# A change to a kernel

A Trainium2 kernel in raw Bass. Each change is traced through the code before it is run; then its result is given, and at the end why.

## The inputs

From the reference program:

~~~python
kernel_name = 'mk_gnn_preln_d4_gnn_r8_7be420'
~~~

The reference program's inputs, by name, type and shape:

~~~text
x: float32 [12500, 64]
src: int32 [200000]
dst: int32 [200000]
L0_gnn_W1: float32 [128, 128]
L0_gnn_b1: float32 [128]
L0_gnn_W2: float32 [128, 64]
L0_gnn_b2: float32 [64]
L1_gnn_W1_root: float32 [64, 64]
L1_gnn_W1_rel: float32 [64, 64]
L1_gnn_b1: float32 [64]
L1_gnn_W2_root: float32 [64, 64]
L1_gnn_W2_rel: float32 [64, 64]
L1_gnn_b2: float32 [64]
L2_gnn_W_src: float32 [64, 64]
L2_gnn_b_src: float32 [64]
L2_gnn_W_dst: float32 [64, 64]
L2_gnn_b_dst: float32 [64]
L3_gnn_W1: float32 [64, 64]
L3_gnn_W2: float32 [64, 64]
L3_gnn_W3: float32 [64, 64]
L3_gnn_W4: float32 [64, 1]
~~~

## The kernel

This version passes the check below. Parts that the changes do not touch are left out, as marked.

~~~python
import concourse.bass as bass
from concourse import mybir
from contextlib import ExitStack
F32 = mybir.dt.float32
BF16 = mybir.dt.bfloat16
I32 = mybir.dt.int32
ALU = mybir.AluOpType
ACT = mybir.ActivationFunctionType
AX = mybir.AxisListType
P = 128
N = 12500
D = 64
# ... lines 13 to 15 left out
BUFS = 4
# ... lines 17 to 21 left out
NODE_COLS = (N + P - 1) // P
NODES = P * NODE_COLS
LAST_NODES = N - (NODE_COLS - 1) * P
NO_NODE = P * P - 1
CHUNK = 7
CHUNK_PAIRS = NODE_COLS // (2 * CHUNK)
DIGIT_BITS = 7
TILES = EDGES // P
# ... lines 30 to 37 left out
        self.eng, self.sem, self.before, self.n = eng, sem, 0, 0
# ... lines 39 to 45 left out
        self.before, self.n = self.done + i * steps, 0
    def end_loop(self, rounds, steps):
        assert self.n == steps, (self.n, steps)
        self.before, self.n = self.done + rounds * steps, 0
# ... lines 50 to 52 left out
    def sb(self, name, shape, dtype):
        return self.ctx.enter_context(self.nc.sbuf_tensor(self.prefix + name, shape, dtype))
    def ps(self, name, shape, dtype):
        return self.ctx.enter_context(self.nc.psum_tensor(self.prefix + name, shape, dtype))
    def sem(self, name):
        if not self.sems:
            self.ctx.callback(self.clear)
        self.sems.append(self.nc.alloc_semaphore(self.prefix + name))
        return self.sems[-1]
# ... lines 62 to 64 left out
def part_wait(eng):
    eng.nop(nofuse=True)
def wait_if(eng, sem, value):
    if not (isinstance(value, int) and value <= 0):
        eng.wait_ge(sem, value)
# ... lines 70 to 75 left out
    return bass.IndirectOffsetOnAxis(ap=ap, axis=0)
# ... lines 77 to 82 left out
        self.ident = s.sb("ident", [P, P], F32)
        self.ident_b = s.sb("ident_b", [P, P], BF16)
        self.up_to = s.sb("up_to", [P, P], F32)
        self.before = s.sb("before", [P, P], F32)
        self.after = s.sb("after", [P, P], F32)
# ... lines 88 to 91 left out
        self.count = s.sb(f"count_{side}", [P, NODE_COLS], F32)
# ... lines 93 to 114 left out
        self.directed = s.sb("directed", [2 * D, D], F32)
# ... lines 116 to 120 left out
        self.steps = s.sb("steps", [2 * D, D], F32)
        self.degree_row = s.sb("degree_row", [P, D], F32)
# ... lines 123 to 150 left out
def load_edges(nc, cst, name, raw, keys, others, key_rows):
    with ExitStack() as ctx:
# ... lines 153 to 160 left out
        turned_done, read_done, rows_stored, link_sem = s.sem("turned"), s.sem("read"), s.sem("stored"), s.sem("link")
# ... lines 162 to 190 left out
        def _(pe):
            for k in range(2):
# ... lines 193 to 195 left out
                for b in range(BLOCKS):
                    g = P if b < BLOCKS - 1 else LAST_TILES
                    last = nc.tensor.transpose(turned[:, b, 0:g], tiles_f[k][0:g, b, :], cst.ident[0:g, 0:g])
                last.then_inc(turned_done, 1)
# ... lines 200 to 225 left out
def count_edges(nc, cst, low, high, o):
    with ExitStack() as ctx:
# ... lines 228 to 234 left out
        rounds = TILES // (2 * GROUP)
        @block.vector
        def _(dve):
            nc.vector.memset(zero_b[:, :], 0.0).then_inc(zeroed, 1)
            def round_(i):
                for b in range(2):
                    wait_if(dve, hot_free, i * 2 + b - 1)
                    at = bass.ds((i * 2 + b) * GROUP, GROUP)
                    one_hot(nc, cst, one_low[:, b, :, :], low[:, at], P)
                    one_hot(nc, cst, one_high[:, b, :, :], high[:, at], NODE_COLS).then_inc(hot_ready, 1)
# ... lines 245 to 248 left out
        def _(pe):
            pe.wait_ge(zeroed, 1)
            nc.tensor.matmul(counted[:, :], zero_b[:, :], zero_b[:, 0:NODE_COLS], start=True, stop=False)
            def round_(i):
                for b in range(2):
                    pe.wait_ge(hot_ready, i * 2 + b + 1)
                    for u in range(GROUP):
                        last = nc.tensor.matmul(counted[:, :], one_low[:, b, u, :], one_high[:, b, u, :],
                                                start=False, stop=False)
                    last.then_inc(hot_free, 1)
            run_rounds(pe, rounds, round_)
            nc.tensor.matmul(counted[:, :], zero_b[:, :], zero_b[:, 0:NODE_COLS], start=False, stop=True).then_inc(sums_done, 1)
def place_nodes(nc, cst, name, o):
    with ExitStack() as ctx:
# ... lines 263 to 273 left out
        def _(pe):
            nc.tensor.matmul(within[:, :], cst.up_to[:, :], o.count[:, :], start=True, stop=True)
            nc.tensor.matmul(totals[:, :], cst.ones[:, :], o.count[:, :], start=True, stop=True).then_inc(prefix_done, 1)
# ... lines 277 to 281 left out
        def _(dve):
            link = Link(dve, link_sem)
            nc.vector.tensor_scalar(o.inv_root[:, :], o.count[:, :], 1.0, None, ALU.max).then_inc(degree_ready, 1)
# ... lines 285 to 301 left out
def sort_edges(nc, cst, name, raw, nodes, key_rows, sorted_edges, fills=(), states=()):
    with ExitStack() as ctx:
# ... lines 304 to 323 left out
        turned_done, low_t_ready, table_ready = s.sem("turned"), s.sem("low_t_ready"), s.sem("table")
# ... lines 325 to 328 left out
        rounds = TILES // (2 * GROUP)
        block = ctx.enter_context(nc.Block())
        @block.sync
        def _(sp):
            flat = key_rows.rearrange("(a e) -> a e", a=1)
            sp.wait_ge(zeroed, 1)
            def round_(i):
                for b in range(2):
                    wait_if(sp, keys_free, i * 2 + b - 1)
                    piece = flat[:, bass.ds((i * 2 + b) * (GROUP * P), GROUP * P)]
                    sp.dma_start(keys[:, b, :, :].rearrange("p g e -> p (g e)"),
                                 piece.to_broadcast([P, GROUP * P])).then_inc(keys_in[b], 16)
# ... lines 341 to 347 left out
            wait_if(sp, filled, 16 * (len(fills) * rounds * 2 + len(states)))
        @block.gpsimd
        def _(pool):
            pool.memset(zeros[:, :], 0.0).then_inc(zeroed, 1)
            pool.iota(place_i[:, :], pattern=[[P, TILES]], base=0, channel_multiplier=0).then_inc(iota_done, 1)
            def round_(i):
                for b in range(2):
                    pool.wait_ge(target_ready, i * 2 + b + 1)
                    part_wait(pool)
# ... lines 357 to 360 left out
            for b in range(2):
                pool.wait_ge(scattered[b], 16 * GROUP * rounds)
        @block.vector
        def _(dve):
# ... lines 365 to 378 left out
            steps = 2
            def round_(i):
                link.iteration(i, steps)
                for b in range(2):
                    group = i * 2 + b
                    at = bass.ds(group * GROUP, GROUP)
# ... lines 385 to 408 left out
                    part_wait(dve)
                    nc.vector.tensor_copy(payload[:, b, :, :], raw.payload[:, at, :])
                    nc.vector.tensor_tensor(target[:, b, :], rank[:, b, :], base[:, b, :], ALU.add).then_inc(target_ready, 1)
# ... lines 412 to 414 left out
        def _(act):
            nc.scalar.copy(place[:, 0, :], nodes.start[:, :]).then_inc(table_ready, 1)
            act.wait_ge(turned_done, 1)
            nc.scalar.copy(low_t[:, 0, :, :], turned[:, 0:GROUP, :]).then_inc(low_t_ready, 1)
            def round_(i):
                for b in range(2):
                    group = i * 2 + b
                    for u in range(GROUP):
                        v = b * GROUP + u
                        act.wait_ge(table_counted, group * GROUP + u + 1)
                        nc.scalar.copy(place[:, (v + 1) % 2, :], table).then_inc(table_ready, 1)
                        if u == TURN_AT and not (isinstance(i, int) and i == rounds - 1 and b == 1):
                            act.wait_ge(turned_done, group + 2)
                            nc.scalar.copy(low_t[:, 1 - b, :, :], turned[:, 0:GROUP, :]).then_inc(low_t_ready, 1)
            run_rounds(act, rounds, round_)
        @block.tensor
        def _(pe):
            def turn(b):
                for u in range(GROUP):
                    last = nc.tensor.transpose(turned[:, u, :], one_low[:, b, u, :], cst.ident_b[:, :])
                last.then_inc(turned_done, 1)
# ... lines 436 to 438 left out
            def round_(i):
                for b in range(2):
                    group = i * 2 + b
                    pe.wait_ge(low_t_ready, group + 1)
                    for u in range(GROUP):
                        v = b * GROUP + u
                        t = group * GROUP + u
                        pe.wait_ge(table_ready, t + 1)
# ... lines 447 to 458 left out
def edge_order(nc, cst, name, order, keys=None, others=None, sorted_edges=None, unsorted=None):
    from_sort = sorted_edges is not None
    with ExitStack() as ctx:
# ... lines 462 to 484 left out
        def _(sp):
# ... lines 486 to 491 left out
            for ends, at in ((keys, key_i), (others, other_i)):
                sp.dma_start(at[0:P - 1, :], ends[0:cut].rearrange("(p t) -> p t", p=P - 1)).then_inc(loaded, 16)
# ... lines 494 to 496 left out
        def _(dve):
# ... lines 498 to 522 left out
            nc.vector.tensor_copy(first_of[:, :], key[:, 0:1].to_broadcast([P, P])).then_inc(firsts_ready, 1)
# ... lines 524 to 533 left out
            nc.vector.tensor_tensor(drops[:, 0:1], drops[:, 0:1], drops[:, 1:2], ALU.add).then_inc(drops_ready, 1)
# ... lines 535 to 537 left out
        def _(pe):
            pe.wait_ge(firsts_ready, 1)
            nc.tensor.matmul(first_rows, first_of[:, :], cst.ident[:, :], start=True, stop=True).then_inc(firsts_turned, 1)
# ... lines 541 to 543 left out
def prepare_weights(nc, cst, w, args):
    (W1, b1, W2, b2, W1_root, W1_rel, g_b1, W2_root, W2_rel, g_b2, W_src, b_src, W_dst, b_dst,
     s_W1, s_W2, s_W3, s_W4) = args
    with ExitStack() as ctx:
# ... lines 548 to 564 left out
        def wide(v, n):
# ... lines 566 to 574 left out
        def _(pe):
            pe.wait_ge(loaded, 16 * len(loads))
            for n in range(4):
                last = nc.tensor.transpose(turned[:, n, 0:D], sides[n][:, :], cst.ident[0:D, 0:D])
            last.then_inc(turned_done, 1)
# ... lines 580 to 582 left out
        def _(dve):
            link = Link(dve, link_sem)
            dve.wait_ge(loaded, 16 * len(loads))
            link(nc.vector.tensor_scalar(w.directed[:, :], w.directed[:, :], 0.5, None, ALU.mult))
            link(nc.vector.tensor_scalar(bias2[:, :, :], bias2[:, :, :], 0.5, None, ALU.mult))
            link(nc.vector.tensor_tensor(w.directed_bias[:, :], bias2[:, 0, :], bias2[:, 1, :], ALU.add))
            link(nc.vector.tensor_scalar(w4[:, :], w4[:, :], 0.0, None, ALU.max))
            link(nc.vector.tensor_copy(w4_wide[:, :], w4[:, 0:1].to_broadcast([D, P])))
            dve.wait_ge(turned_done, 1)
            for n, to in enumerate((w.conv[0], w.conv[1], w.steps)):
# ... lines 593 to 595 left out
            link(nc.vector.tensor_copy(w.degree_row[:, :], v_ps[:, :]))
def normalise(nc, link, act_part, out, x, t):
    wide = [P, CHUNK, D]
    part_wait(link.eng)
    link(nc.vector.reduce_sum(t.mean[:, :], x, AX.X))
    link(nc.vector.tensor_scalar(t.mean[:, :], t.mean[:, :], 1.0 / D, None, ALU.mult))
    link(nc.vector.tensor_tensor(t.centred[:, :, :], x, t.mean[:, :].unsqueeze(2).to_broadcast(wide), ALU.subtract))
    link(nc.vector.tensor_tensor(t.squares[:, :, :], t.centred[:, :, :], t.centred[:, :, :], ALU.mult))
    part_wait(link.eng)
    act_part(nc.vector.reduce_sum(t.var[:, :], t.squares[:, :, :], AX.X))
    link(nc.vector.reciprocal(t.std[:, :], t.std[:, :]))
    link(nc.vector.scalar_tensor_tensor(out=out, in0=t.centred[:, :, :], scalar=0.0,
                                        in1=t.std[:, :].unsqueeze(2).to_broadcast(wide), op0=ALU.max, op1=ALU.mult))
# ... lines 609 to 618 left out
def fill_starts(nc, cst, order, nodes, target_table, fill):
    with ExitStack() as ctx:
# ... lines 621 to 631 left out
        def _(dve):
            def round_(j):
                for b in range(2):
                    wait_if(dve, scattered[b], j * (16 * CHUNK))
                    part_wait(dve)
                    nc.vector.tensor_copy(starts[:, b, :], nodes.start_row[:, bass.ds((j * 2 + b) * CHUNK, CHUNK)]).then_inc(starts_ready, 1)
            run_rounds(dve, CHUNK_PAIRS, round_)
        @block.gpsimd
        def _(pool):
            pool.wait_ge(loaded, 16)
            for chunk in range(NODE_COLS // CHUNK):
                b = chunk % 2
                pool.wait_ge(starts_ready, chunk + 1)
                for c in range(CHUNK):
                    pool.indirect_dma_start(out=fill[:, :], out_offset=rows(starts[:, b, c:c + 1]),
                                            in_=ends[:, chunk * CHUNK + c, :], in_offset=None, bounds_check=EDGES - 1,
# ... lines 648 to 651 left out
def first_layer_tables(nc, cst, w, order, nodes, x, x_sb, source_table, target_table, fill):
    with ExitStack() as ctx:
# ... lines 654 to 656 left out
        h_t = s.sb("h_t", [D, CHUNK, P], F32)
# ... lines 658 to 663 left out
        var_ready, std_ready, h_ready, turned_done = s.sem("var"), s.sem("std"), s.sem("h"), s.sem("turned")
        h_t_ready, products_done, ends_ready = s.sem("h_t"), s.sem("products"), s.sem("ends")
        stored, scattered, first_in, first_out = s.sem("stored"), s.sem("scattered"), s.sem("first_in"), s.sem("first_out")
# ... lines 667 to 669 left out
        def _(pool):
            pool.memset(x_sb[:, last_col, :], 0.0).then_inc(padded, 1)
            def round_(j):
                for b in range(2):
                    pool.wait_ge(ends_ready, j * 2 + b + 1)
                    part_wait(pool)
# ... lines 676 to 681 left out
            pool.wait_ge(stored, 16 * NODE_COLS // CHUNK * 2)
            start_partitions(pool, order, target_table, fill, firsts, first_in, first_out)
        @block.sync
        def _(sp):
# ... lines 686 to 688 left out
            def round_(j):
                for b in range(2):
                    sp.wait_ge(ends_ready, j * 2 + b + 1)
                    for table, half in ((target_table, 0), (source_table, 1)):
                        sp.dma_start(table.rearrange("(p c) f -> p c f", p=P)[:, bass.ds((j * 2 + b) * CHUNK, CHUNK), :],
                                     ends[:, b, :, half * H:half * H + H]).then_inc(stored, 16)
            run_rounds(sp, CHUNK_PAIRS, round_)
            sp.wait_ge(stored, 16 * NODE_COLS // CHUNK * 2)
        @block.scalar
        def _(act):
            def root(chunk):
                act.wait_ge(var_ready, chunk + 1)
                nc.scalar.activation(t.std[:, :], t.var[:, :], ACT.Sqrt, bias=cst.eps[:, 0:1], scale=1.0 / D).then_inc(std_ready, 1)
            root(0)
            def round_(j):
                for b in range(2):
                    act.wait_ge(turned_done, j * 2 + b + 1)
                    nc.scalar.copy(h_t[:, :, :], turned[:, 0:CHUNK, :]).then_inc(h_t_ready, 1)
                    if not (isinstance(j, int) and j == CHUNK_PAIRS - 1 and b == 1):
# ... lines 708 to 710 left out
        def _(pe):
            def round_(j):
                for b in range(2):
                    pe.wait_ge(h_ready, j * 2 + b + 1)
                    part_wait(pe)
                    for c in range(CHUNK):
                        last = nc.tensor.transpose(turned[:, c, :], h[:, b, c, :], cst.ident[:, :])
                    last.then_inc(turned_done, 1)
                    pe.wait_ge(h_t_ready, j * 2 + b + 1)
                    wait_if(pe, ends_ready, j * 2 + b)
                    for c in range(CHUNK):
                        last = nc.tensor.matmul(products[:, c, :], h_t[:, c, :], w.edge_in[:, :], start=True, stop=True)
                    last.then_inc(products_done, 1)
            run_rounds(pe, CHUNK_PAIRS, round_)
        @block.vector
        def _(dve):
            link = Link(dve, link_sem)
            def hidden(j, b):
                chunk = j * 2 + b
                at = bass.ds(chunk * CHUNK, CHUNK)
                def act_part(ins):
                    ins.then_inc(var_ready, 1)
                    dve.wait_ge(std_ready, chunk + 1)
                normalise(nc, link, act_part, h[:, b, :, :], x_sb[:, at, :], t)
                nc.vector.tensor_tensor(x_sb[:, at, :], x_sb[:, at, :], h[:, b, :, :], ALU.add).then_inc(h_ready, 1)
# ... lines 736 to 738 left out
            def round_(j):
                link.iteration(j, 2 * 6)
                for b in range(2):
                    chunk = j * 2 + b
                    if not (isinstance(j, int) and j == CHUNK_PAIRS - 1 and b == 1):
                        hidden(j + b, 1 - b)
                    dve.wait_ge(products_done, chunk + 1)
                    wait_if(dve, stored, j * (16 * 2 * 2))
                    wait_if(dve, scattered, j * (16 * 2 * CHUNK))
                    part_wait(dve)
                    nc.vector.tensor_copy(ends[:, b, :, 0:H], products[:, 0:CHUNK, 0:H])
                    nc.vector.tensor_copy(starts[:, b, :], nodes.start_row[:, bass.ds(chunk * CHUNK, CHUNK)])
                    nc.vector.tensor_tensor(ends[:, b, :, H:2 * H], products[:, 0:CHUNK, H:2 * H],
                                            w.edge_bias[:, :].unsqueeze(1).to_broadcast([P, CHUNK, H]),
                                            ALU.add).then_inc(ends_ready, 1)
            run_rounds(dve, CHUNK_PAIRS, round_)
def sum_mlp_over_edges(nc, cst, name, order, table, state, fill, count=None):
    with ExitStack() as ctx:
# ... lines 757 to 764 left out
        stored = [s.sem(f"stored{b}") for b in range(BUFS)]
# ... lines 766 to 768 left out
        if count is not None:
            low, high, counted_nodes = count
# ... lines 771 to 777 left out
        def past_end(i, b, ahead):
            return isinstance(i, int) and i == ROUNDS - 1 and b + ahead >= BUFS
        @block.sync
        def _(sp):
            def load_ends(group, b):
                sp.dma_start(ends[:, b % 2, :, :].rearrange("p u f -> p (u f)"),
                             fill_v[:, bass.ds(group * (GROUP * H), GROUP * H)]).then_inc(ends_in[b % 2], 16)
# ... lines 785 to 788 left out
            def round_(i):
                for b in range(BUFS):
# ... lines 791 to 795 left out
                    sp.dma_start(state_v[:, bass.ds(group * (GROUP * H), GROUP * H)],
                                 got[:, b, :, :].rearrange("p u f -> p (u f)")).then_inc(stored[b], 16)
            run_rounds(sp, ROUNDS, round_)
            for b in range(BUFS):
                sp.wait_ge(stored[b], 16 * ROUNDS)
        @block.gpsimd
        def _(pool):
            gather_groups(pool, table, got, idx, idx_ready, stored, gathered)
            add_carry(pool, order, state, carry_sb, carry_ready, stored, carry_added)
        @block.scalar
        def _(act):
            def stage(group, b):
                nc.scalar.copy(idx[:, b % BUFS, :], order.gather_rows[:, bass.ds(group * GROUP, GROUP)]).then_inc(idx_ready, 1)
# ... lines 809 to 824 left out
        def _(dve):
            def fill_step(first, b, u):
                before = ends[:, b % 2, u - 1, :] if u else ends[:, 1 - b % 2, GROUP - 1, :]
                wait_if(dve, ends_step, first + u)
                nc.vector.scalar_tensor_tensor(
                    out=ends[:, b % 2, u, :], in0=before, scalar=order.same[:, bass.ds(first + u, 1)],
                    in1=ends[:, b % 2, u, :], op0=ALU.mult, op1=ALU.add).then_inc(ends_step, 1)
            def sum_step(first, b, u):
                before = got[:, b, u - 1, :] if u else got[:, (b - 1) % BUFS, GROUP - 1, :]
                wait_if(dve, scanned, first + u)
                nc.vector.scalar_tensor_tensor(
                    out=got[:, b, u, :], in0=before, scalar=order.same[:, bass.ds(first + u, 1)],
                    in1=got[:, b, u, :], op0=ALU.mult, op1=ALU.add).then_inc(scanned, 1)
            def add_ends(i, group, b):
                dve.wait_ge(gathered[b % BUFS], (i + b // BUFS + 1) * (16 * GROUP))
                dve.wait_ge(ends_step, (group + 1) * GROUP)
                nc.vector.tensor_tensor(got[:, b % BUFS, :, :], got[:, b % BUFS, :, :], ends[:, b % 2, :, :],
                                        ALU.add).then_inc(added, 1)
            nc.vector.memset(got[:, BUFS - 1, GROUP - 1, :], 0.0).then_inc(cleared, 1)
            nc.vector.memset(ends[:, 1, GROUP - 1, :], 0.0).then_inc(cleared, 1)
            if count is not None:
# ... lines 846 to 851 left out
            def round_(i):
                for b in range(BUFS):
                    group = i * BUFS + b
                    more = not past_end(i, b, 1)
                    if count is not None:
                        wait_if(dve, hot_free, group - 1)
                        at = bass.ds(group * GROUP, GROUP)
                        one_hot(nc, cst, one_low[:, b % 2, :, :], low[:, at], P)
                        one_hot(nc, cst, one_high[:, b % 2, :, :], high[:, at], NODE_COLS).then_inc(hot_ready, 1)
# ... lines 861 to 870 left out
            if count is not None:
                dve.wait_ge(sums_done, 1)
                nc.vector.tensor_copy(counted_nodes.count[:, :], counted)
# ... lines 874 to 876 left out
        def _(pe):
            if count is not None:
                pe.wait_ge(hot_ready, 1)
                nc.tensor.matmul(counted, zero_b[:, :], zero_b[:, 0:NODE_COLS], start=True, stop=False)
                def round_(i):
                    for b in range(BUFS):
                        pe.wait_ge(hot_ready, i * BUFS + b + 1)
                        for u in range(GROUP):
                            last = nc.tensor.matmul(counted, one_low[:, b % 2, u, :], one_high[:, b % 2, u, :],
                                                    start=False, stop=False)
                        last.then_inc(hot_free, 1)
# ... lines 888 to 892 left out
def gather_groups(pool, table, got, idx, idx_ready, stored, gathered):
    def round_(i):
        for b in range(BUFS):
            pool.wait_ge(idx_ready, i * BUFS + b + 1)
            wait_if(pool, stored[b], i * 16)
            part_wait(pool)
# ... lines 899 to 902 left out
def add_carry(pool, order, state, carry_sb, carry_ready, stored, carry_added):
    pool.wait_ge(carry_ready, 1)
    for b in range(BUFS):
        pool.wait_ge(stored[b], 16 * ROUNDS)
    pool.indirect_dma_start(out=state[:, :], out_offset=rows(order.first_end[:, 0:1]), in_=carry_sb[:, :],
                            in_offset=None, compute_op=ALU.add).then_inc(carry_added, 16)
    pool.wait_ge(carry_added, 16)
def sum_over_edges(nc, cst, name, order, table, state):
    with ExitStack() as ctx:
# ... lines 912 to 918 left out
        stored = [s.sem(f"stored{b}") for b in range(BUFS)]
# ... lines 920 to 923 left out
        def _(sp):
            def round_(i):
                for b in range(BUFS):
                    group = i * BUFS + b
                    sp.wait_ge(scanned, (group + 1) * GROUP)
                    sp.dma_start(state_v[:, bass.ds(group * (GROUP * D), GROUP * D)],
                                 got[:, b, :, :].rearrange("p u f -> p (u f)")).then_inc(stored[b], 16)
            run_rounds(sp, ROUNDS, round_)
            for b in range(BUFS):
                sp.wait_ge(stored[b], 16 * ROUNDS)
        @block.gpsimd
        def _(pool):
            gather_groups(pool, table, got, idx, idx_ready, stored, gathered)
            add_carry(pool, order, state, carry_sb, carry_ready, stored, carry_added)
        @block.scalar
        def _(act):
            def stage(group, b):
                nc.scalar.copy(idx[:, b % BUFS, :], order.gather_rows[:, bass.ds(group * GROUP, GROUP)]).then_inc(idx_ready, 1)
            for group in range(AHEAD):
                stage(group, group)
            def round_(i):
                for b in range(BUFS):
                    group = i * BUFS + b
                    if not (isinstance(i, int) and i == ROUNDS - 1 and b + AHEAD >= BUFS):
# ... lines 948 to 951 left out
        def _(dve):
            nc.vector.memset(got[:, BUFS - 1, GROUP - 1, :], 0.0).then_inc(cleared, 1)
            dve.wait_ge(cleared, 1)
            def round_(i):
                for b in range(BUFS):
                    first = (i * BUFS + b) * GROUP
                    dve.wait_ge(gathered[b], (i + 1) * (16 * GROUP))
                    for u in range(GROUP):
                        before = got[:, b, u - 1, :] if u else got[:, (b - 1) % BUFS, GROUP - 1, :]
                        nc.vector.scalar_tensor_tensor(
                            out=got[:, b, u, :], in0=before, scalar=order.same[:, bass.ds(first + u, 1)],
                            in1=got[:, b, u, :], op0=ALU.mult, op1=ALU.add).then_inc(scanned, 1)
                        dve.wait_ge(scanned, first + u + 1)
            run_rounds(dve, ROUNDS, round_)
            dve.wait_ge(carried, 1)
            nc.vector.tensor_copy(carry_sb[:, :], carry_ps[:, :]).then_inc(carry_ready, 1)
        @block.tensor
        def _(pe):
            pe.wait_ge(scanned, EDGE_COLS)
            nc.tensor.matmul(carry_ps[:, :], order.carry[:, :], got[:, BUFS - 1, GROUP - 1, :],
                             start=True, stop=True).then_inc(carried, 1)
def update_nodes(nc, cst, name, kind, sums, weights, nodes_of, w, x_sb, h_sb, tables, out=None):
    width = 2 * D if kind == "edge" else D
    with ExitStack() as ctx:
        s = Scope(nc, ctx, name)
        t = Temps(s)
        idx = s.sb("idx", [P, 2, 2, CHUNK], I32)
        sum_sb = s.sb("sum_sb", [P, 2, 2, CHUNK, width], F32)
        pair = s.sb("pair", [P, CHUNK, 2 * D], F32)
        pair_t = s.sb("pair_t", [P, CHUNK, P], F32)
        y = s.sb("y", [P, CHUNK, D], F32)
        degree = s.sb("degree", [P, NODE_COLS], F32)
        to_table = s.sb("to_table", [P, 2, 2, CHUNK, D], F32)
# ... lines 985 to 995 stand in the diff
        var_ready, std_ready, table_ready, stored = s.sem("var"), s.sem("std"), s.sem("table"), s.sem("stored")
        link_sem = s.sem("link")
        block = ctx.enter_context(nc.Block())
        rounds = CHUNK_PAIRS
        wide = [P, CHUNK, D]
        normal = kind in ("edge", "conv2", "directed")
        of_sums = len(sums)
        @block.gpsimd
        def _(pool):
            def round_(j):
                for b in range(2):
                    pool.wait_ge(idx_ready, j * 2 + b + 1)
                    part_wait(pool)
                    for c in range(CHUNK):
                        for k, (order, state) in enumerate(sums):
                            pool.indirect_dma_start(out=sum_sb[:, b, k, c, :], out_offset=None, in_=state[:, :],
                                                    in_offset=rows(idx[:, b, k, c:c + 1])).then_inc(summed[b], 16)
            run_rounds(pool, rounds, round_)
        @block.sync
        def _(sp):
            if tables:
                def round_(j):
                    for b in range(2):
                        sp.wait_ge(table_ready, j * 2 + b + 1)
                        for k, table in enumerate(tables):
                            sp.dma_start(table.rearrange("(p c) f -> p c f", p=P)[:, bass.ds((j * 2 + b) * CHUNK, CHUNK), :],
                                         to_table[:, b, k, :, :]).then_inc(stored, 16)
                run_rounds(sp, rounds, round_)
                sp.wait_ge(stored, 16 * len(tables) * 2 * rounds)
            if out is not None:
                sp.wait_ge(table_ready, 2 * rounds)
                last_col = NODE_COLS - 1
                sp.dma_start(out[0:last_col * P, :].rearrange("(c p) f -> p c f", p=P), x_sb[:, 0:last_col, :]).then_inc(stored, 16)
                sp.dma_start(out[last_col * P:N, :], x_sb[0:LAST_NODES, last_col, :]).then_inc(stored, 16)
                sp.wait_ge(stored, 32)
        @block.scalar
        def _(act):
            def make_pair(j, b):
                chunk = j * 2 + b
                at = bass.ds(chunk * CHUNK, CHUNK)
                if kind == "edge":
                    return
                act.wait_ge(summed[b], (j + 1) * (16 * CHUNK * of_sums))
                wait_if(act, turned_done, chunk)
                if kind == "directed":
                    for c in range(CHUNK):
                        for k in range(2):
                            last = nc.scalar.activation(pair[:, c, k * D:k * D + D], sum_sb[:, b, k, c, :], ACT.Copy,
                                                        scale=nodes_of[k].inv_root[:, bass.ds(chunk * CHUNK + c, 1)])
                    last.then_inc(pair_ready, 1)
# ... lines 1046 to 1051 stand in the diff
                    chunk = j * 2 + b
                    act.wait_ge(turned_done, chunk + 1)
# ... lines 1054 to 1068 stand in the diff
                    pe.wait_ge(pair_ready, chunk + 1)
                    wait_if(pe, pair_t_ready, chunk)
                    for c in range(CHUNK):
                        last = nc.tensor.transpose(turned[:, c, :], pair[:, c, :], cst.ident[:, :])
                    last.then_inc(turned_done, 1)
                    pe.wait_ge(pair_t_ready, chunk + 1)
                    wait_if(pe, product_taken, chunk)
# ... lines 1076 to 1092 stand in the diff
            def stage_rows(b, at):
                part_wait(dve)
                for k, (order, state) in enumerate(sums):
                    last = nc.vector.tensor_copy(idx[:, b, k, :], nodes_of[order].end_row[:, at])
                last.then_inc(idx_ready, 1)
            if kind == "edge":
                link(nc.vector.tensor_tensor(degree[:, :], nodes_of[0].count[:, :], nodes_of[1].count[:, :], ALU.add))
            for b in range(2):
                stage_rows(b, slice(b * CHUNK, (b + 1) * CHUNK))
            def chunk_steps(j, b, more):
                chunk = j * 2 + b
                at = bass.ds(chunk * CHUNK, CHUNK)
                if kind == "edge":
                    dve.wait_ge(summed[b], (j + 1) * (16 * CHUNK * 2))
                    wait_if(dve, turned_done, chunk)
                    nc.vector.tensor_tensor(pair[:, :, :], sum_sb[:, b, 0, :, :], sum_sb[:, b, 1, :, :], ALU.add).then_inc(pair_ready, 1)
                dve.wait_ge(pair_ready, chunk + 1)
                if more:
                    stage_rows(b, bass.ds((chunk + 2) * CHUNK, CHUNK))
                by_degree = {"edge": (degree, w.edge_out_bias),
                             "step": (nodes_of[0].count, w.degree_row), "last": (nodes_of[0].count, w.degree_row)}
                if kind in by_degree:
                    count, row = by_degree[kind]
                    link(nc.vector.tensor_tensor(y[:, :, :], row[:, :].unsqueeze(1).to_broadcast(wide),
                                                 count[:, at].unsqueeze(2).to_broadcast(wide), ALU.mult))
                    bias = y[:, :, :]
                else:
                    row = {"conv1": w.conv_bias[0], "conv2": w.conv_bias[1], "directed": w.directed_bias}[kind]
                    bias = row[:, :].unsqueeze(1).to_broadcast(wide)
# ... lines 1122 to 1128 stand in the diff
                    ins.then_inc(table_ready, 1)
                    dve.wait_ge(table_ready, chunk + 1)
                    if kind == "conv1":
                        part_wait(dve)
                        link(nc.vector.tensor_copy(h_sb[:, at, :], to_table[:, b, 0, :, :]))
                    return
                if kind in ("conv2", "last"):
                    link(nc.vector.tensor_scalar(y[:, :, :], y[:, :, :], 0.0, None, ALU.max))
                ins = nc.vector.tensor_tensor(x_sb[:, at, :], x_sb[:, at, :], y[:, :, :], ALU.add)
                if kind == "last":
                    ins.then_inc(table_ready, 1)
                    dve.wait_ge(table_ready, chunk + 1)
                    return
                link(ins)
# ... lines 1143 to 1149 stand in the diff
                    nc.vector.tensor_copy(to_table[:, b, 0, :, :], h_sb[:, at, :]).then_inc(table_ready, 1)
                elif kind == "conv2":
                    for k in range(2):
                        last = nc.vector.tensor_tensor(to_table[:, b, k, :, :], h_sb[:, at, :],
# ... lines 1154 to 1168 stand in the diff
                for b in range(2):
# ... lines 1170 to 1175 stand in the diff
        return nc.dram_tensor(name, shape, dtype, kind="Internal").ap()
    key_rows = dram("key_rows", [EDGES])
    by_src_edges, by_dst_edges = dram("by_src_edges", [EDGES, 2], I32), dram("by_dst_edges", [EDGES, 2], I32)
    source_table, target_table = dram("source_table", [NODES, H]), dram("target_table", [NODES, H])
    tables = [dram("table0", [NODES, D]), dram("table1", [NODES, D])]
    wide_states = [dram(f"wide_state{k}", [EDGES + P, H]) for k in range(2)]
    states = [dram(f"state{k}", [EDGES + P, D]) for k in range(2)]
    fills = [dram(f"fill{k}", [EDGES, H]) for k in range(2)]
    with ExitStack() as ctx:
        s = Scope(nc, ctx, "")
        cst = Constants(s)
        nodes_of = [Nodes(s, side) for side in ("src", "dst")]
        dst_low, dst_high = s.sb("dst_low", [P, TILES], BF16), s.sb("dst_high", [P, TILES], BF16)
        constants(nc, cst)
        with ExitStack() as raw_ctx:
            r = Scope(nc, raw_ctx, "raw_")
            raw = EdgeColumns(r, dst_low, dst_high)
            load_edges(nc, cst, "ld_", raw, src, dst, key_rows)
            count_edges(nc, cst, raw.low[0], raw.high[0], nodes_of[0])
            place_nodes(nc, cst, "by_src_", nodes_of[0])
            sort_edges(nc, cst, "sort_", raw, nodes_of[0], key_rows, by_src_edges, fills,
                       [(wide_states[0], H), (wide_states[1], H), (states[0], D), (states[1], D)])
        orders = [Order(s, side) for side in ("src", "dst")]
        unsorted = s.sb("unsorted", [P, 1], I32)
        edge_order(nc, cst, "src_order_", orders[0], sorted_edges=by_src_edges)
# ... lines 1201 to 1204 left out
        first_layer_tables(nc, cst, w, orders[0], nodes_of[0], x, x_sb, source_table, target_table, fills[0])
        sum_mlp_over_edges(nc, cst, "e0_", orders[0], source_table, wide_states[0], fills[0],
                           count=(dst_low, dst_high, nodes_of[1]))
        place_nodes(nc, cst, "by_dst_", nodes_of[1])
        with nc.If(nc.values_load(unsorted[0:1, 0:1], min_val=0, max_val=EDGES) > 0):
            with ExitStack() as raw_ctx:
                raw = EdgeColumns(Scope(nc, raw_ctx, "raw_dst_"), dst_low, dst_high)
                load_edges(nc, cst, "ld_dst_", raw, dst, src, key_rows)
                sort_edges(nc, cst, "sort_dst_", raw, nodes_of[1], key_rows, by_dst_edges)
            edge_order(nc, cst, "sorted_dst_order_", orders[1], sorted_edges=by_dst_edges)
        fill_starts(nc, cst, orders[1], nodes_of[1], target_table, fills[1])
        sum_mlp_over_edges(nc, cst, "e1_", orders[1], source_table, wide_states[1], fills[1])
        h_sb = s.sb("h_sb", [P, NODE_COLS, D], F32)
        update_nodes(nc, cst, "ne_", "edge", [(0, wide_states[0]), (1, wide_states[1])], w.edge_out, nodes_of, w,
                     x_sb, h_sb, tables[:1])
        sum_over_edges(nc, cst, "c1_", orders[1], tables[0], states[1])
        update_nodes(nc, cst, "n1_", "conv1", [(1, states[1])], w.conv[0], nodes_of, w, x_sb, h_sb, tables[:1])
        sum_over_edges(nc, cst, "c2_", orders[1], tables[0], states[1])
        update_nodes(nc, cst, "n2_", "conv2", [(1, states[1])], w.conv[1], nodes_of, w, x_sb, h_sb, tables)
        sum_over_edges(nc, cst, "d0_", orders[0], tables[1], states[0])
        sum_over_edges(nc, cst, "d1_", orders[1], tables[0], states[1])
        update_nodes(nc, cst, "nd_", "directed", [(0, states[0]), (1, states[1])], w.directed, nodes_of, w,
                     x_sb, h_sb, tables[:1])
        for step in range(1, 4):
            sum_over_edges(nc, cst, f"p{step}_", orders[0], tables[0], states[0])
            update_nodes(nc, cst, f"s{step}_", "last" if step == 3 else "step", [(0, states[0])], w.steps, nodes_of, w,
                         x_sb, h_sb, [] if step == 3 else tables[:1], out if step == 3 else None)
# ... lines 1232 to 1234 left out
def kernel(**inputs):
# ... lines 1236 to 1241 left out
    for name in _INS:
        a = _np.ascontiguousarray(inputs[name])
        arrays[f"in_{name}_dram"] = a
        args.append(nc.dram_tensor(f"in_{name}_dram", a.shape, _mybir.dt.from_np(a.dtype), kind="ExternalInput").ap())
    out = nc.dram_tensor("out_0_dram", (N, D), F32, kind="ExternalOutput").ap()
# ... lines 1247 to 1249 left out
~~~

## The check

Each version is built for the chip and then run in the instruction-level simulator with its race detector on. The run must end, and the outputs must be finite and agree with the reference within bounds. A version can fail by a data race, a semaphore race, a deadlock, NaN or inf, wrong values, a read of memory that it has not written, or a refusal by the build. The simulator fills memory that was never written with NaN and refuses most reads of bytes that still belong to an earlier tile.

## Change 1, to the kernel above

~~~diff
--- before.py
+++ after.py
@@ -985,11 +985,12 @@
         turned = s.ps("turned", [P, 8, P], F32)
         product = s.ps("product", [P, 8, D], F32)
         if kind == "directed":
-            new_h, h_t = s.sb("new_h", [P, CHUNK, D], F32), s.sb("h_t", [D, CHUNK, P], F32)
+            new_h, h_t = s.sb("new_h", [P, 2, CHUNK, D], F32), s.sb("h_t", [D, CHUNK, P], F32)
+            step_y = s.sb("step_y", [P, CHUNK, D], F32)
             h_turned = s.ps("h_turned", [D, 8, P], F32)
             step_product = s.ps("step_product", [P, 8, D], F32)
             h_ready, h_turned_done, h_t_ready = s.sem("h"), s.sem("h_turned"), s.sem("h_t")
-            step_done = s.sem("step")
+            step_done, step_taken, step_bias = s.sem("step"), s.sem("step_taken"), s.sem("step_bias")
         idx_ready, summed = s.sem("idx_ready"), [s.sem("summed0"), s.sem("summed1")]
         pair_ready, turned_done, pair_t_ready = s.sem("pair"), s.sem("turned"), s.sem("pair_t")
         product_done, product_taken = s.sem("product"), s.sem("taken")
@@ -1046,6 +1047,9 @@
                 else:
                     nc.scalar.copy(pair[:, :, 0:D], h_sb[:, at, :])
                     nc.scalar.copy(pair[:, :, D:2 * D], sum_sb[:, b, 0, :, :]).then_inc(pair_ready, 1)
+            def take_turned_h(chunk):
+                act.wait_ge(h_turned_done, chunk + 1)
+                nc.scalar.copy(h_t[:, :, :], h_turned[:, 0:CHUNK, :]).then_inc(h_t_ready, 1)
             make_pair(0, 0)
             def round_(j):
                 for b in range(2):
@@ -1054,15 +1058,27 @@
                     nc.scalar.copy(pair_t[:, :, :], turned[:, 0:CHUNK, :]).then_inc(pair_t_ready, 1)
                     if not (isinstance(j, int) and j == rounds - 1 and b == 1):
                         make_pair(j + b, 1 - b)
+                    if kind == "directed" and not (isinstance(j, int) and chunk == 0):
+                        take_turned_h(chunk - 1)
                     if normal:
                         act.wait_ge(var_ready, chunk + 1)
                         nc.scalar.activation(t.std[:, :], t.var[:, :], ACT.Sqrt, bias=cst.eps[:, 0:1], scale=1.0 / D).then_inc(std_ready, 1)
-                    if kind == "directed":
-                        act.wait_ge(h_turned_done, chunk + 1)
-                        nc.scalar.copy(h_t[:, :, :], h_turned[:, 0:CHUNK, :]).then_inc(h_t_ready, 1)
             run_rounds(act, rounds, round_)
+            if kind == "directed":
+                take_turned_h(2 * rounds - 1)
         @block.tensor
         def _(pe):
+            def step_product_of(chunk, b):
+                pe.wait_ge(h_ready, chunk + 1)
+                part_wait(pe)
+                for c in range(CHUNK):
+                    last = nc.tensor.transpose(h_turned[:, c, :], new_h[:, b, c, :], cst.ident[:, :])
+                last.then_inc(h_turned_done, 1)
+                pe.wait_ge(h_t_ready, chunk + 1)
+                wait_if(pe, step_taken, chunk)
+                for c in range(CHUNK):
+                    last = nc.tensor.matmul(step_product[:, c, :], h_t[:, c, :], w.steps[0:D, :], start=True, stop=True)
+                last.then_inc(step_done, 1)
             def round_(j):
                 for b in range(2):
                     chunk = j * 2 + b
@@ -1076,17 +1092,11 @@
                     for c in range(CHUNK):
                         last = nc.tensor.matmul(product[:, c, :], pair_t[:, c, :], weights[:, :], start=True, stop=True)
                     last.then_inc(product_done, 1)
-                    if kind == "directed":
-                        pe.wait_ge(h_ready, chunk + 1)
-                        part_wait(pe)
-                        for c in range(CHUNK):
-                            last = nc.tensor.transpose(h_turned[:, c, :], new_h[:, c, :], cst.ident[:, :])
-                        last.then_inc(h_turned_done, 1)
-                        pe.wait_ge(h_t_ready, chunk + 1)
-                        for c in range(CHUNK):
-                            last = nc.tensor.matmul(step_product[:, c, :], h_t[:, c, :], w.steps[0:D, :], start=True, stop=True)
-                        last.then_inc(step_done, 1)
+                    if kind == "directed" and not (isinstance(j, int) and chunk == 0):
+                        step_product_of(chunk - 1, 1 - b)
             run_rounds(pe, rounds, round_)
+            if kind == "directed":
+                step_product_of(2 * rounds - 1, 1)
         @block.vector
         def _(dve):
             link = Link(dve, link_sem)
@@ -1122,7 +1132,7 @@
                 dve.wait_ge(product_done, chunk + 1)
                 nc.vector.tensor_tensor(y[:, :, :], product[:, 0:CHUNK, :], bias, ALU.add).then_inc(product_taken, 1)
                 dve.wait_ge(product_taken, chunk + 1)
-                if tables:
+                if tables and kind != "directed":
                     wait_if(dve, stored, j * (16 * 2 * len(tables)))
                 if kind in ("conv1", "step"):
                     ins = nc.vector.tensor_scalar(to_table[:, b, 0, :, :], y[:, :, :], 0.0, None, ALU.max)
@@ -1143,7 +1153,7 @@
                 def act_part(ins):
                     ins.then_inc(var_ready, 1)
                     dve.wait_ge(std_ready, chunk + 1)
-                to_h = new_h[:, :, :] if kind == "directed" else h_sb[:, at, :]
+                to_h = new_h[:, b, :, :] if kind == "directed" else h_sb[:, at, :]
                 normalise(nc, link, act_part, to_h, x_sb[:, at, :], t)
                 if kind == "edge":
                     part_wait(dve)
@@ -1154,15 +1164,25 @@
                                                        nodes_of[k].inv_root[:, at].unsqueeze(2).to_broadcast(wide), ALU.mult)
                     last.then_inc(table_ready, 1)
                 elif kind == "directed":
-                    nc.vector.tensor_tensor(y[:, :, :], w.degree_row[:, :].unsqueeze(1).to_broadcast(wide),
-                                            nodes_of[0].count[:, at].unsqueeze(2).to_broadcast(wide),
-                                            ALU.mult).then_inc(h_ready, 1)
-                    nc.vector.tensor_copy(h_sb[:, at, :], new_h[:, :, :])
-                    dve.wait_ge(step_done, chunk + 1)
-                    link(nc.vector.tensor_tensor(y[:, :, :], step_product[:, 0:CHUNK, :], y[:, :, :], ALU.add))
-                    nc.vector.tensor_scalar(to_table[:, b, 0, :, :], y[:, :, :], 0.0, None, ALU.max).then_inc(table_ready, 1)
-                    dve.wait_ge(table_ready, chunk + 1)
-            steps = {"edge": 2 * 8, "conv1": 2, "conv2": 2 * 8, "directed": 2 * 8, "step": 2, "last": 4}[kind]
+                    part_wait(dve)
+                    nc.vector.tensor_copy(h_sb[:, at, :], new_h[:, b, :, :]).then_inc(h_ready, 1)
+                    if not (isinstance(j, int) and chunk == 0):
+                        first_step(chunk - 1, 1 - b, j + b - 1)
+            def first_step(chunk, b, j):
+                at = bass.ds(chunk * CHUNK, CHUNK)
+                wait_if(dve, table_ready, chunk)
+                part_wait(dve)
+                nc.vector.tensor_tensor(step_y[:, :, :], w.degree_row[:, :].unsqueeze(1).to_broadcast(wide),
+                                        nodes_of[0].count[:, at].unsqueeze(2).to_broadcast(wide),
+                                        ALU.mult).then_inc(step_bias, 1)
+                dve.wait_ge(step_bias, chunk + 1)
+                dve.wait_ge(step_done, chunk + 1)
+                nc.vector.tensor_tensor(step_y[:, :, :], step_product[:, 0:CHUNK, :], step_y[:, :, :], ALU.add).then_inc(step_taken, 1)
+                dve.wait_ge(step_taken, chunk + 1)
+                wait_if(dve, stored, j * (16 * 2))
+                part_wait(dve)
+                nc.vector.tensor_scalar(to_table[:, b, 0, :, :], step_y[:, :, :], 0.0, None, ALU.max).then_inc(table_ready, 1)
+            steps = {"edge": 2 * 8, "conv1": 2, "conv2": 2 * 8, "directed": 2 * 7, "step": 2, "last": 4}[kind]
             link.start_loop()
             def round_(j):
                 link.iteration(j, steps)
@@ -1170,6 +1190,8 @@
                     chunk_steps(j, b, not (isinstance(j, int) and j == rounds - 1))
             run_rounds(dve, rounds, round_)
             link.end_loop(rounds, steps)
+            if kind == "directed":
+                first_step(2 * rounds - 1, 1, rounds - 1)
 def graph_layers(nc, x, src, dst, *weights_and_out):
     weights, out = weights_and_out[:-1], weights_and_out[-1]
     def dram(name, shape, dtype=F32):
~~~

### Trace

1. The diff, in order.
   - Allocation: `new_h` gains a buffer axis of 2, `step_y` [P, 7, 64] is new, and semaphores `step_taken` and `step_bias` are new.
   - Scalar: `take_turned_h(chunk)` is new. It runs for chunk-1 before the std activation, and once for chunk 13 after the loop.
   - Tensor: `step_product_of(chunk, b)` is delayed by one chunk, waits on `step_taken`, and has a tail call (13, 1).
   - Vector: the early `stored` wait is skipped for "directed", and `to_h` becomes `new_h[:, b]`.
   - Vector: `h_ready` moves to the copy into `h_sb`, `first_step` is delayed by one chunk, link steps go from 2*8 to 2*7, and there is a tail `first_step(13, 1, 6)`.

2. Constants. `NODE_COLS` = ceil(12500/128) = 98, so `CHUNK_PAIRS` = 7 and there are chunks 0..13. `2 * rounds - 1` = 13, buffer 1, round 6. This matches the tail calls.

3. Space and banks. `new_h` goes from 1792 to 3584 bytes per partition and `step_y` adds 1792, for 3584 bytes of growth. The "edge" call has `sum_sb` 7168 bytes larger and lacks `new_h` (3584), `h_t` (3584) and `step_y` (1792). So "directed" exceeds a size that already fits by 1792 bytes; the full total cannot be formed. PSUM does not change: `turned` 4096, `product` 2048, `h_turned` 4096, `step_product` 2048 bytes, all whole banks, 6 of 8.

4. Guard for chunk 0. Could a register j reach chunk -1? `run_rounds` is in lines left out. Existing waits such as `wait_if(dve, hot_free, i * 2 + b - 1)` would ask for -1 at a register i of 0, and `wait_if` skips only integers. That indicates round 0 is traced with integer 0, and then `chunk == 0` skips correctly. The last round is likewise compared as an integer elsewhere. The printed lines give no contrary sign.

5. Link count. A directed chunk links the `x_sb` add (1) and, in `normalise`, reduce_sum, mean scale, centred, squares, reciprocal and scalar_tensor_tensor (6). That is 7, twice per round 14 = `2 * 7`. `first_step` uses no link, so the tail after `end_loop` does not disturb the count.

6. `new_h` read after write. The scalar_tensor_tensor is linked, and `part_wait` precedes the copy whose completion raises `h_ready`. Tensor waits for `h_ready` >= chunk+1, so its transpose reads the finished buffer b. In the loop `step_product_of(chunk - 1, 1 - b)` picks: at chunk 1, chunk 0 buffer 0; at chunk 2, chunk 1 buffer 1; the tail uses buffer 1. Parity agrees.

7. `new_h` write after read. Chunk 2 rewrites buffer 0. Before that, Vector ran `first_step(0, 0, 0)` inside chunk 1, with `step_done` >= 1. That increment follows the transposes of chunk 0, and those waited on `h_ready` 1, the end of the `h_sb` copy. Both readers are finished. Chunk 8 similarly follows `step_done` >= 7, covering chunk 6.

8. `h_turned` and `h_t`. Transposes for chunk n overwrite `h_turned` after Tensor has waited `h_t_ready` >= n in its previous call, so Scalar's copy has ended. Scalar overwrites `h_t` for chunk n after `h_turned_done` >= n+1. Vector no longer waits for the earlier step product before raising `h_ready`; does anything protect the chunk n-1 matmuls? They precede those transposes on Tensor, and the Trainium skill's TensorE matmul and clock gate page says matmuls start and complete in program order. The increment sits on the last transpose itself, so the old reads of `h_t` are over.

9. `step_product`. Writing chunk n waits `step_taken` >= n, raised by Vector's read of chunk n-1. Vector reads after `step_done` >= n+1. At n = 0 there is no earlier reader. Same-bank overlap between Tensor and Vector is therefore excluded; during that read Tensor can be writing only `turned`, `product` or `h_turned`, in other banks.

10. `step_y`. For chunk n, `wait_if(dve, table_ready, chunk)` waits out the max of chunk n-1, which read it. The bias write is followed by `step_bias` >= n+1, the in-place add by `step_taken` >= n+1. Each link in the chain waits for completion. The add has one PSUM and one SBUF input, which is legal for Vector.

11. `to_table` and `stored`. One table gives 16 per chunk.
    - Chunk 1 (traced at j=1, b=0) passes round 0: value 0.
    - Chunk 2 (traced at j=1, b=1) passes round 1 and waits 32. Only chunks 0 and 1 can have been stored since `table_ready` is 2, so 32 means both complete.
    - Chunk 3 (j=2, b=0) again waits 32, already established, and rewrites buffer 1 after chunk 1's store.
    - The tail waits 192; chunk 12's call already waited 192 when exactly 12 stores existed.
    Could chunk 12's partial increments satisfy the tail early? The earlier wait on the same engine closes that. A register value of 0 at j=1 is met at once and needs no store.

12. Store side. Sync waits `table_ready` >= chunk+1; increments are 14 in all, in chunk order, because each max waits for the previous one. Its end wait is 224, matching 14 stores.

13. Removed waits. Vector lost the same-chunk `step_done` and `table_ready` waits, and the early `stored` wait. `y` is now only the conv result: its reader, the `x_sb` add, is linked before the next product add writes it. `h_sb` has no other reader in "directed". `t.std` is read by a linked instruction before `var_ready` rises again.

14. Deadlock, middle trip n. Tensor needs `pair_ready` n+1 (Scalar at n-1), `product_taken` n (Vector n-1), then `h_ready` n, raised in Vector n-1 before its `first_step(n-2)`. It needs `h_t_ready` n: Scalar at n copies `pair_t`, makes pair n+1, then takes turned h n-1. Pair n+1 needs gathers whose indices Vector staged in n-1. `step_taken` >= n-1 comes from Vector n-1, whose `step_done` n-1 came from Tensor n-1. Vector n waits for std n+1, which follows that h copy. No edge returns to a later action.

15. First and last trips. At n = 0 all three engines skip the delayed part: Scalar goes straight to std, Vector raises `h_ready` 1. At the tail, Vector raises `h_ready` 14 and handles chunk 12, then waits `step_done` 14; Tensor and Scalar tails exchange `h_turned_done` 14 and `h_t_ready` 14. Every wait has its increment.

16. Indices and values. `first_step` recomputes `at` from its own chunk, so degree counts and table columns match. The arithmetic is still max(product + degree bias, 0).

17. Weighing. No fault was found. The riskiest new access is the rewrite of `new_h[:, b]` two chunks later, closed by `dve.wait_ge(step_done, chunk + 1)` in the intervening `first_step`. Remaining doubt lies in the unseen `run_rounds` and in register expressions containing `- 1`. The forecast is a pass.

Verdict before the run: it passes the check (chance of passing: 87 in 100).

### Result

The version passed the check.

## Why change 1 passed

A near version failed with a data race:

~~~text
RaceCondition: Single-core race (core 0)
READ(nd_step_y) without proper synchronization with prior op WRITE(nd_step_y) which is DVE instruction #17415, but this READ is only synchronized with DVE instructions through #17413.
Prior Instruction I-21057 : DVE TensorTensor out=[dt.float32@nd_step_y_set:[[448, 128], [1, 448]]] in=[dt.float32@degree_row_set:[[64, 128], [0, 7], [1, 64]], dt.float32@count_src_set:[[98, 128], [1, 7], [0, 64]]] op=AluOpType.mult 
[cut]
~~~

From that version to this one:

~~~diff
--- before.py
+++ after.py
@@ -991,5 +991,5 @@
             step_product = s.ps("step_product", [P, 8, D], F32)
             h_ready, h_turned_done, h_t_ready = s.sem("h"), s.sem("h_turned"), s.sem("h_t")
-            step_done, step_taken = s.sem("step"), s.sem("step_taken")
+            step_done, step_taken, step_bias = s.sem("step"), s.sem("step_taken"), s.sem("step_bias")
         idx_ready, summed = s.sem("idx_ready"), [s.sem("summed0"), s.sem("summed1")]
         pair_ready, turned_done, pair_t_ready = s.sem("pair"), s.sem("turned"), s.sem("pair_t")
@@ -1171,6 +1171,10 @@
             def first_step(chunk, b, j):
                 at = bass.ds(chunk * CHUNK, CHUNK)
+                wait_if(dve, table_ready, chunk)
+                part_wait(dve)
                 nc.vector.tensor_tensor(step_y[:, :, :], w.degree_row[:, :].unsqueeze(1).to_broadcast(wide),
-                                        nodes_of[0].count[:, at].unsqueeze(2).to_broadcast(wide), ALU.mult)
+                                        nodes_of[0].count[:, at].unsqueeze(2).to_broadcast(wide),
+                                        ALU.mult).then_inc(step_bias, 1)
+                dve.wait_ge(step_bias, chunk + 1)
                 dve.wait_ge(step_done, chunk + 1)
                 nc.vector.tensor_tensor(step_y[:, :, :], step_product[:, 0:CHUNK, :], step_y[:, :, :], ALU.add).then_inc(step_taken, 1)
~~~

Rule, from the near version's message and the Trainium skill's VectorE page: program order on Vector does not make a same-engine read after write safe, so a wait on a completed increment or an explicit drain must stand between the two.

`first_step` writes `step_y` with the degree `ALU.mult`, then the next Vector compute instruction adds `step_product` to it in place. The near version stood only `dve.wait_ge(step_done, chunk + 1)` between them. `step_done` comes from Tensor, whose chain goes back to `h_ready` on the earlier `h_sb` copy, so it vouches for nothing about the multiply issued afterwards. The message says this: the `READ(nd_step_y)` was synchronized only through DVE #17413, while the multiply (I-21057) is #17415.

This version puts `.then_inc(step_bias, 1)` on the multiply and `dve.wait_ge(step_bias, chunk + 1)` before the add. The multiply is issued once per chunk, in chunk order, so chunk n needs n+1.

The near diff also adds `wait_if(dve, table_ready, chunk)`, which orders the previous chunk's `ALU.max` read of `step_y` before the next multiply. The printed message does not test that second wait alone.

In the kernel before the change, the multiply carried `h_ready`, and Tensor waited for it before the work ending in `step_done`. That protected `y`. Moving `h_ready` to the copy removed that cover.

On a chip. No chip run of this version is shown, and a pass in the simulator leaves that open.

The trace in hindsight. Step 10 decided it: it names `step_bias` >= n+1 between the bias write and the in-place add, and `table_ready` >= n before the next bias write. Step 17 ranked the `new_h[:, b]` rewrite as riskiest, though the near run broke at `step_y`; step 10 had already closed that place.

Recounted: 7 links per chunk and 14 per round, 3584 bytes of growth, 1792 bytes above "edge", 6 PSUM banks, `stored` values 0, 32, 32, 192 and 224.

Step 4 inferred the integer first and last rounds from the printed waits and guards, since `run_rounds` is left out. The pass settles, for the simulator, that doubt and the register expressions with `- 1` named in step 17.

To carry over. When a software-pipelining change moves an increment off an instruction, check each later same-engine read of that instruction's output: a wait on another engine helps only if its chain starts at or after that write.
